# A change to a kernel

A Trainium2 kernel in raw Bass for eight cores. Each change is traced through the code before it is run; then its result is given, and at the end why.

## The inputs

From the reference program:

~~~python
kernel_name = 'mk_prb_d1_jaxref_1024_a08d0b'
def setup_inputs(seed: int = 0):
    np.random.seed(seed)
    _w = jnp.asarray
    def _L0_attn_setup():
        import jax, jax.numpy as jnp
        import numpy as np
        NUM_HEADS = 16
        PAD_ID = 0.0
        key = jax.random.key(seed)
        ks = jax.random.split(key, 9)
        B, T, C = (2, 2048, 1024)
        x = jax.random.normal(ks[0], (B, T, C), dtype=jnp.float32)
        lim = (6.0 / (C + C)) ** 0.5
        def w(k):
            return jax.random.uniform(k, (C, C), dtype=jnp.float32, minval=-lim, maxval=lim)
        def b(k):
            return jax.random.uniform(k, (C,), dtype=jnp.float32)
        return {'x': x, 'wq_w': w(ks[1]), 'wq_b': b(ks[2]), 'wk_w': w(ks[3]), 'wk_b': b(ks[4]), 'wv_w': w(ks[5]), 'wv_b': b(ks[6]), 'wo_w': w(ks[7]), 'wo_b': b(ks[8])}
    _L0_attn_in = _L0_attn_setup()
    def _L0_ffn_setup():
        import jax, jax.numpy as jnp
        import numpy as np
        B, S, D_MODEL, D_HIDDEN = (4, 2048, 1024, 4096)
        def act_quant(x):
            scale = 127.0 / jnp.clip(jnp.max(jnp.abs(x), axis=-1, keepdims=True), 1e-05)
            return jnp.clip(jnp.round(x * scale), -128, 127) / scale
        def weight_quant(w):
            scale = 1.0 / jnp.clip(jnp.mean(jnp.abs(w)), 1e-05)
            return jnp.clip(jnp.round(w * scale), -1, 1) / scale
        def bit_linear(x, w):
            xq = x + jax.lax.stop_gradient(act_quant(x) - x)
            wq = w + jax.lax.stop_gradient(weight_quant(w) - w)
            return jnp.einsum('bsd,hd->bsh', xq, wq)
        def depthwise_conv1d(x_bcl, w, b):
            y = jax.lax.conv_general_dilated(x_bcl, w, window_strides=(1,), padding=[(1, 1)], dimension_numbers=('NCH', 'OIH', 'NCH'), feature_group_count=x_bcl.shape[1])
            return y + b[None, :, None]
        key = jax.random.key(seed)
        ks = jax.random.split(key, 5)
        lim1 = 1.0 / np.sqrt(D_MODEL)
        lim2 = 1.0 / np.sqrt(D_HIDDEN)
        limc = 1.0 / np.sqrt(3.0)
        return {'x': jax.random.normal(ks[0], (B, S, D_MODEL), dtype=jnp.float32), 'w1': jax.random.uniform(ks[1], (D_HIDDEN, D_MODEL), jnp.float32, -lim1, lim1), 'conv_w': jax.random.uniform(ks[2], (D_HIDDEN, 1, 3), jnp.float32, -limc, limc), 'conv_b': jax.random.uniform(ks[3], (D_HIDDEN,), jnp.float32, -limc, limc), 'w2': jax.random.uniform(ks[4], (D_MODEL, D_HIDDEN), jnp.float32, -lim2, lim2)}
    _L0_ffn_in = _L0_ffn_setup()
    _d = {
        "L0_attn_x": _L0_attn_in["x"],
        "L0_attn_wq_w": _L0_attn_in["wq_w"],
        "L0_attn_wq_b": _L0_attn_in["wq_b"],
        "L0_attn_wk_w": _L0_attn_in["wk_w"],
        "L0_attn_wk_b": _L0_attn_in["wk_b"],
        "L0_attn_wv_w": _L0_attn_in["wv_w"],
        "L0_attn_wv_b": _L0_attn_in["wv_b"],
        "L0_attn_wo_w": _L0_attn_in["wo_w"],
        "L0_attn_wo_b": _L0_attn_in["wo_b"],
        "L0_ffn_w1": _L0_ffn_in["w1"],
        "L0_ffn_conv_w": _L0_ffn_in["conv_w"],
        "L0_ffn_conv_b": _L0_ffn_in["conv_b"],
        "L0_ffn_w2": _L0_ffn_in["w2"],
    }
    _x0 = _d["L0_attn_x"]
    _d["L0_attn_x"] = jax.random.normal(jax.random.fold_in(jax.random.key(seed), 1), (8, 2048, 1024), dtype=_x0.dtype)
    del _x0
    return _d
~~~

## The kernel

This version passes the check below. Parts that the changes do not touch are left out, as marked.

~~~python
import numpy as np
import ml_dtypes
from contextlib import ExitStack
import concourse.bass as bass
import concourse.mybir as mybir
from concourse.bass_utils import run_bass_kernel_spmd
from concourse.alu_op_type import AluOpType as OP
F32 = mybir.dt.float32
BF16 = mybir.dt.bfloat16
FP8 = mybir.dt.float8e4
I32 = mybir.dt.int32
RSEED = float(0x5F3759DF)
AF = mybir.ActivationFunctionType
AX = mybir.AxisListType.X
T, C, H, DH, DF = 2048, 1024, 16, 64, 4096
NT = T // 128
NCH = C // 128
NJC = DF // 128
NHP = H // 2
QB = 512
NQB = T // QB
TBS = 512
NTB = T // TBS
M32 = 12582912.0
M64 = 6755399441055744.0
EPS = 1e-5
# ... lines 27 to 29 left out
NP = 5
NB1 = 4
def _build():
    nc = bass.Bass("TRN2", target_bir_lowering=False)
    def din(name, shape, dt=F32):
        return nc.dram_tensor(name, list(shape), dt, kind="ExternalInput").ap()
# ... lines 36 to 45 left out
    out_d = nc.dram_tensor("out", [T, C], F32, kind="ExternalOutput").ap()
    w1q_d = nc.dram_tensor("w1q_stage", [NJC // 2, 128, 2048], FP8, kind="Internal").ap()
    w2q_d = nc.dram_tensor("w2q_stage", [NJC // 2, 128, 2048], FP8, kind="Internal").ap()
    res_d = nc.dram_tensor("res_stage", [T, C], F32, kind="Internal").ap()
    st = ExitStack()
    E = st.enter_context
    semn, cnt = {}, {}
    def sem(name):
        if name not in semn:
            semn[name] = E(nc.semaphore(name))
            cnt[name] = 0
        return semn[name]
    def inc(name, by=1):
        sem(name); cnt[name] += by
        return cnt[name]
    def val(name):
        sem(name); return cnt[name]
    identf = E(nc.sbuf_tensor("identf_s", [128, 128], F32))
    identb = E(nc.sbuf_tensor("identb_s", [128, 128], BF16))
    ones128 = E(nc.sbuf_tensor("ones128_s", [128, 128], F32))
    bqc = E(nc.sbuf_tensor("bqc", [128, 8], F32))
    bkc = E(nc.sbuf_tensor("bkc", [128, 8], F32))
    bvc = E(nc.sbuf_tensor("bvc", [128, 8], F32))
    cws = E(nc.sbuf_tensor("cws", [128, 96], F32))
    cwe = E(nc.sbuf_tensor("cwe_s", [128, 192], F32))
    cbc = E(nc.sbuf_tensor("cbc", [128, 32], F32))
    meff = E(nc.sbuf_tensor("meff", [128, 1], F32))
    meffneg = E(nc.sbuf_tensor("meffneg", [128, 1], F32))
    keep = E(nc.sbuf_tensor("keep", [128, 16], F32))
    negm = E(nc.sbuf_tensor("negm", [128, 16], F32))
    rstd = E(nc.sbuf_tensor("rstd", [128, 16], F32))
    nmr = E(nc.sbuf_tensor("nmr", [128, 16], F32))
    mvar = E(nc.sbuf_tensor("mvar", [128, 2 * 16], F32))
    mvv = mvar.ap().rearrange("p (t k) -> p t k", k=2)
    ln_w = E(nc.sbuf_tensor("ln_w", [128, 4 * 2], F32))
    shc = E(nc.sbuf_tensor("shc", [128, 16], F32))
    bst = E(nc.sbuf_tensor("bst", [128, 2 * 12], F32))
    wsum = E(nc.sbuf_tensor("wsum", [128, 2 * 32], F32))
    sw = E(nc.sbuf_tensor("sw", [128, 2], F32))
    mw = E(nc.sbuf_tensor("mw", [128, 2], F32))
    tiny = E(nc.sbuf_tensor("tiny", [128, 16], F32))
    mx4 = E(nc.sbuf_tensor("mx4", [128, 4], F32))
    rc4 = E(nc.sbuf_tensor("rc4", [128, 4], F32))
    rden = E(nc.sbuf_tensor("rden", [128, 8], F32))
    xqT = E(nc.sbuf_tensor("xqT", [128, NCH * 2048], BF16))
    xqTv = xqT.ap().rearrange("p (c t) -> p c t", c=NCH)
    att = ExitStack()
    A = att.enter_context
    xnT = A(nc.sbuf_tensor("xnT", [128, NCH * 2048], BF16))
    xnTv = xnT.ap().rearrange("p (c t) -> p c t", c=NCH)
    wv_sb = A(nc.sbuf_tensor("wv_sb", [128, 2 * 4096], BF16))
    wqk = A(nc.sbuf_tensor("wqk", [128, 4 * 1024], BF16))
    g_xh = nc.sbuf_tensor("xhead", [128, 8 * 1024], F32); xh = g_xh.__enter__()
    g_xh.__exit__(None, None, None)
    ctx = A(nc.sbuf_tensor("ctx", [128, NCH * 2048], BF16))
    ctxv = ctx.ap().rearrange("p (c t) -> p c t", c=NCH)
    strm = A(nc.sbuf_tensor("strm", [128, 4 * 1024], F32))
    g_z8 = nc.sbuf_tensor("z8", [128, 4 * 1024], FP8); z8 = g_z8.__enter__()
    g_z8.__exit__(None, None, None)
    qbuf = A(nc.sbuf_tensor("qbuf", [128, 2 * 1024], BF16))
    kT = A(nc.sbuf_tensor("kroll", [128, 2 * 2048], BF16))
    kTv = kT.ap().rearrange("p (s t) -> p s t", s=2)
    qz = A(nc.sbuf_tensor("qz", [128, 4 * 1024], BF16))
    v_sb = A(nc.sbuf_tensor("v_sb", [128, NT * H * 65], BF16))
    v_v = v_sb.ap().rearrange("p (t h d) -> p t h d", t=NT, h=H)
    probs = A(nc.sbuf_tensor("probs", [128, NP * 1024], BF16))
    cn = A(nc.sbuf_tensor("cn", [128, 2 * 512], BF16))
    cnv = cn.ap().rearrange("p (s q d) -> p s q d", s=2, q=4)
    psV = A(nc.psum_tensor("psV", [128, 1024], F32))
    psQ = A(nc.psum_tensor("psQ", [128, 1024], F32))
    psS = A(nc.psum_tensor("psS", [128, 2048], F32))
    blk = E(nc.Block())
    def on(engname, fn):
        getattr(blk, engname)(fn)
    def w_src(ch):
        if ch < W1CH:
            r, h = ch // 4, ch % 4
            return w1_d[r * 128:(r + 1) * 128, h * 1024:(h + 1) * 1024]
        return w2_d[(ch - W1CH) * 128:(ch - W1CH + 1) * 128, :]
    NW = W1CH + W2CH
    NIT = NHP * NQB
    NSTEP = NIT * NT
    HS = NT - 5
# ... lines 129 to 153 left out
    for kind, n in strm_items:
        for part in range(parts[kind]):
# ... lines 156 to 158 left out
            if kind == "x" and part == 3:
                ready_x[n] = i
            if kind == "m" and part == 0:
                ready_m = i
        acc += weight[kind]
# ... lines 164 to 170 left out
    for it in range(NIT):
# ... lines 172 to 176 left out
        if it < NIT - 2:
            big.insert(1 if it >= 4 else 0, ("q", it + 2, 0))
        for m, job in enumerate(big):
            due[job] = max(HS + 1, s0 + (0, 4, 8, 10)[m])
# ... lines 181 to 187 left out
    kinds = ["v", "v"]
    cur, nxt = None, 0
    credit = 0.0
    for step in range(HS, NSTEP):
        cap = cap_full if step < 25 * NT else cap_less
        credit = min(credit + cap[step % NT], 4.0)
        while credit > 0.3:
            if cur is None:
                ready = [jb for jb in wait_list if due[jb] <= step]
                if not ready or step < ends[-2] + evac_steps[kinds[-2]]:
                    break
                small = [jb for jb in ready if jb[0] in "txm"]
                cur, nxt = (small or ready)[0], 0
                wait_list.remove(cur)
            step_pieces[step].append((cur, nxt))
            credit -= piece_cost[cur[0]]
            nxt += 1
            if nxt == n_pieces[cur[0]]:
                ends.append(step)
                kinds.append(cur[0])
                cur = None
    assert cur is None and not wait_list, (cur, wait_list)
    first_z = min(i for i in range(NSTEP) for e in step_strm[i] if e[0] == "z")
    done_at = {jb: step for step in range(NSTEP) for jb, p in step_pieces[step]}
    assert done_at[("m", 0, 0)] < first_z and done_at[("x", NT - 1, 1)] < first_z
    assert all(done_at[("q", it, 0)] < it * NT - 2 for it in range(2, NIT))
    assert all(done_at[("k", hp, b)] < hp * 64 + 4 * b - 2 for hp in range(1, NHP) for b in range(4))
    assert all(done_at[("v", ti, q)] < q * 128 + ti - 1 for q in range(1, 4) for ti in range(NT))
    last_piece = {k: n - 1 for k, n in n_pieces.items()}
    step_jobs = {i: [j for j, p in step_pieces[i] if p == last_piece[j[0]]] for i in range(NSTEP)}
# ... lines 218 to 221 left out
    NJOB = len(jobs)
    J_QKV = max(n for n, j in enumerate(jobs) if j[0] in "kqv") + 1
    J_X = max(n for n, j in enumerate(jobs) if j[0] == "x") + 1
# ... lines 225 to 228 left out
    def slot(j):
        n = jidx[j] % 2
        return psQ[:, n * 512:(n + 1) * 512]
    loads = [e for e in strm_items if e[0] in "wxz"]
    lidx = {e: n for n, e in enumerate(loads)}
    def strm_slot(e):
        b = lidx[e] % 4
        return strm[:, b * 1024:(b + 1) * 1024]
    def a_sync(q):
# ... lines 238 to 243 left out
        def z_store(ch):
# ... lines 245 to 247 left out
            if ch < W1CH:
# ... lines 249 to 251 left out
                src = src.rearrange("p (j m) -> p j m", j=4)
            else:
                m = ch - W1CH
                dst = w2q_d[m // 2, :, (m % 2) * 1024:(m % 2 + 1) * 1024]
            q.dma_start(out=dst, in_=src).then_inc(sem(f"wqst{b}"), 16)
        for n, (kind, m) in enumerate(loads):
            b = n % 4
            if n >= 4:
                q.wait_ge(sem("sm_done"), n - 3)
            src = x_d[m * 128:(m + 1) * 128, :] if kind == "x" else w_src(m)
            q.dma_start(out=strm[:, b * 1024:(b + 1) * 1024],
                        in_=src).then_inc(sem(f"sm_l{b}"), 16)
            if n >= 4 and loads[n - 4][0] == "z":
                z_store(loads[n - 4][1])
        for ch in range(NW - 4, NW):
            z_store(ch)
    on("sync", a_sync)
    WQST = 16 * (NW // 4)
    def a_gload(g):
# ... lines 271 to 274 left out
        def dep(instr):
            instr.then_inc(sem("gv"), 1)
            gv[0] += 1
            g.wait_ge(sem("gv"), gv[0])
        def rsqrt(p):
            cols = slice(2 * p, 2 * p + 2)
            ve, y, a, b = (ln_w[:, 2 * k:2 * k + 2] for k in range(4))
            g.wait_ge(sem("ln_v"), 2 * (p + 1))
            dep(g.tensor_scalar(ve, mvv[:, cols, 1], EPS, None, OP.add))
            dep(g.tensor_scalar(y.bitcast(I32), ve.bitcast(I32), -0.5, RSEED, OP.mult, OP.add))
            for r in range(3):
# ... lines 286 to 290 left out
            dep(g.tensor_tensor(rstd[:, cols], y, a, OP.mult))
            dep(g.tensor_scalar(negm[:, cols], mvv[:, cols, 0], -1.0, None, OP.mult))
            g.tensor_tensor(nmr[:, cols], negm[:, cols], rstd[:, cols],
                            OP.mult).then_inc(sem("ln_s"), 1)
# ... lines 295 to 319 left out
    def a_scalar_consts(s):
        s.dma_start(out=identb[:], in_=idb_d[:]).then_inc(sem("cstb"), 16)
        for dst, src in [(bqc[:], bq_d[:]), (bkc[:], bk_d[:])]:
            s.dma_start(out=dst, in_=src).then_inc(sem("cstq"), 16)
    on("scalar", a_scalar_consts)
    CST = 16 * 6
    def a_scalar(s):
        def norm(i):
            if i % 2 == 0:
                s.wait_ge(sem("ln_s"), i // 2 + 1)
            if i >= 2:
                s.wait_ge(sem("ln_t"), 2 * (i - 1))
            b = i % 2
            s.activation(out=qbuf[:, b * 1024:(b + 1) * 1024],
                         in_=xh[:, (i % 8) * 1024:(i % 8 + 1) * 1024],
                         func=AF.Identity, bias=nmr[:, i:i + 1],
                         scale=rstd[:, i:i + 1]).then_inc(sem("ln_x"), 1)
        def tile_evac(i):
            for half in range(2):
                n = 2 * i + half
                s.wait_ge(sem("ln_t"), n + 1)
                s.activation(out=xnTv[:, 4 * half:4 * half + 4, i * 128:(i + 1) * 128],
                             in_=psS[:, 1024 + half * 512:1536 + half * 512].rearrange(
                                 "p (c t) -> p c t", c=4),
                             func=AF.Identity).then_inc(sem("ln_e"), 1)
        def exps(i):
            s.wait_ge(sem("p_s"), i + 1)
            if i >= NP:
                s.wait_ge(sem("p_pv"), i - NP + 1)
            b = 0 if i < HS else i % 2
            s.activation(out=probs[:, (i % NP) * 1024:(i % NP + 1) * 1024],
                         in_=psS[:, b * 1024:(b + 1) * 1024],
                         func=AF.Exp, scale=0.125, bias=-B0).then_inc(sem("p_e"), 1)
# ... lines 353 to 362 left out
    def a_tensor(t):
# ... lines 364 to 377 left out
        def piece(job, p):
            kind, a, b = job
            if p == 0 and jidx[job] >= 2:
                t.wait_ge(sem("pq_ev"), jidx[job] - 1)
            ps = slot(job)
# ... lines 383 to 412 left out
            elif kind == "x":
                t.wait_ge(sem("xq_w"), a + 1)
                for j in range(4):
                    o = (a % 2) * 1024 + (4 * b + j) * 128
                    mm = t.matmul(ps[:, j * 128:(j + 1) * 128], qbuf[:, o:o + 128], identb[:],
                                  start=True, stop=True)
            else:
                t.wait_ge(sem("ws_r"), 1)
                mm = t.matmul(ps[:, 0:2], ones128[:], tiny[:, 2:4], start=True, stop=True)
            if p == last_piece[kind]:
                mm.then_inc(sem("pq_pe"), 1)
        def scores(g):
# ... lines 425 to 430 left out
            elif g > HS:
                t.wait_ge(sem("p_e"), g - 1)
            b = 0 if g < HS else g % 2
            if kc == 0:
                t.wait_ge(sem("pq_ev"), jidx[("q", it, 0)] + 1)
            if it % NQB == 0 and kc % 4 == 0:
                t.wait_ge(sem("pq_ev"), jidx[("k", hp, kc // 4)] + 1)
            for hh in range(2):
# ... lines 439 to 443 left out
        def pv(g):
# ... lines 445 to 449 left out
            for hh in range(2):
                if kc == 0 and it >= 1:
                    t.wait_ge(sem("cn_w"), 2 * (it - 1) + hh + 1)
                for qt in range(4):
                    o = (g % NP) * 1024 + hh * 512 + qt * 128
                    mm = t.matmul(psV[:, hh * 512 + qt * 65:hh * 512 + (qt + 1) * 65],
                                  probs[:, o:o + 128], v_v[:, kc, 2 * hp + hh, :],
                                  start=(kc == 0 and qt == 0), stop=(kc == NT - 1),
                                  skip_group_check=True)
            mm.then_inc(sem("p_pv"), 1)
# ... lines 460 to 479 left out
    def a_vector(v):
# ... lines 481 to 484 left out
        v.wait_ge(sem("p0v"), 2)
        v.tensor_scalar(tiny[:, 1:2], tiny[:, 0:1], 2.0 ** 30, None,
                        OP.mult).then_inc(sem("p0v"), 1)
        v.wait_ge(sem("p0v"), 3)
        v.tensor_scalar(meff[:], tiny[:, 1:2], M64, M32,
                        OP.mult, OP.add).then_inc(sem("p0v"), 1)
        v.wait_ge(sem("p0v"), 4)
        v.tensor_scalar(meffneg[:], meff[:], -1.0, None, OP.mult).then_inc(sem("p0v"), 1)
        v.wait_ge(sem("p0v"), 5)
        dv = [0]
        def dep(instr):
            instr.then_inc(sem("dv"), 1)
            dv[0] += 1
        def stats(i):
            b = i % 8
            c = lambda j, k: bst[:, (i % 2) * 12 + j:(i % 2) * 12 + k]
            xt = xh[:, b * 1024:(b + 1) * 1024]
            v.wait_ge(sem(f"x_l{b}"), 16 * (i // 8 + 1))
            v.bn_stats(c(0, 6), xt[:, 0:512])
            dep(v.bn_stats(c(6, 12), xt[:, 512:1024]))
            v.wait_ge(sem("dv"), dv[0])
            dep(v.bn_aggr(mvar[:, 2 * i:2 * i + 2], c(0, 12)))
            v.wait_ge(sem("dv"), dv[0])
            v.tensor_scalar(keep[:, i:i + 1], xt[:, 0:1], mvar[:, 2 * i:2 * i + 1], 0.0,
                            OP.subtract, OP.not_equal).then_inc(sem("ln_v"), 1)
        def evac(job):
            kind, a, b = job
            ps = slot(job)
            v.wait_ge(sem("pq_pe"), jidx[job] + 1)
            if kind == "k":
                if a >= 2:
                    v.wait_ge(sem("p_s"), 64 * (a - 1))
                v.tensor_scalar(kTv[:, a % 2, b * 512:(b + 1) * 512], ps, bkc[:, a:a + 1], None,
                                OP.add).then_inc(sem("pq_ev"), 1)
            elif kind == "q":
                hp, o = a // NQB, (a % 4) * 1024
                if a == 0:
                    v.wait_ge(sem("qz0"), 1)
                if a >= 4:
                    v.wait_ge(sem("p_s"), NT * (a - 3))
                v.tensor_scalar(qz[0:64, o:o + 512], ps[0:64, :], bqc[0:64, hp:hp + 1], None,
                                OP.add)
                v.tensor_scalar(qz[64:128, o + 512:o + 1024], ps[64:128, :],
                                bqc[64:128, hp:hp + 1], None, OP.add).then_inc(sem("pq_ev"), 1)
            elif kind == "v":
                v.tensor_scalar(v_v[:, a, 4 * b:4 * b + 4, 0:64],
                                ps[:, 0:256].rearrange("p (h d) -> p h d", h=4),
                                keep[:, a:a + 1], None, OP.mult)
                v.tensor_copy(v_v[:, a, 4 * b:4 * b + 4, 64:65],
                              keep[:, a:a + 1].unsqueeze(1).to_broadcast([128, 4, 1])
                              ).then_inc(sem("pq_ev"), 1)
            elif kind == "t":
                hp, qb = a // NQB, a % NQB
                v.tensor_scalar(ctxv[:, hp, qb * 512:(qb + 1) * 512], ps, bvc[:, hp:hp + 1], None,
                                OP.add).then_inc(sem("pq_ev"), 1)
            elif kind == "x":
                v.tensor_copy(xqTv[:, 4 * b:4 * b + 4, a * 128:(a + 1) * 128],
                              ps.rearrange("p (c t) -> p c t", c=4)).then_inc(sem("pq_ev"), 1)
            else:
                v.tensor_scalar(mw[:], ps[:, 0:2], 1.0 / (C * DF), 1e-5,
                                OP.mult, OP.max).then_inc(sem("pq_ev"), 1)
                v.wait_ge(sem("pq_ev"), jidx[job] + 1)
                v.reciprocal(sw[:], mw[:])
                v.tensor_scalar(cws[:], cws[:], mw[:, 0:1], None, OP.mult)
                v.tensor_scalar(cwe[:], cwe[:], mw[:, 0:1], None,
                                OP.mult).then_inc(sem("wmv"), 1)
        def norm(it):
# ... lines 552 to 565 left out
        def strm_wait(e):
            n = lidx[e]
            v.wait_ge(sem(f"sm_l{n % 4}"), 16 * (n // 4 + 1))
        def strm_task(kind, n, part):
# ... lines 570 to 573 left out
            elif kind == "x":
# ... lines 575 to 582 left out
                elif part == 2:
                    v.wait_ge(sem("dv"), dv[0])
                    dep(v.tensor_scalar(tiny[:, 6:7], tiny[:, 5:6], 1e-5, None, OP.max))
                    v.wait_ge(sem("dv"), dv[0])
                    v.tensor_scalar(tiny[:, 7:8], tiny[:, 6:7], 1.0 / 127.0, None, OP.mult)
                    dep(v.reciprocal(tiny[:, 8:9], tiny[:, 6:7]))
                    v.wait_ge(sem("dv"), dv[0])
                    dep(v.tensor_scalar(tiny[:, 9:10], tiny[:, 8:9], 127.0, None, OP.mult))
                else:
                    v.wait_ge(sem("dv"), dv[0])
                    v.tensor_scalar(xt, xt, tiny[:, 9:10], meff[:, 0:1],
                                    OP.mult, OP.add).then_inc(sem("xq_a"), 1)
                    v.wait_ge(sem("xq_a"), 2 * n + 2)
                    if n < 2:
                        v.wait_ge(sem("ln_t"), 2 * NT)
                    else:
                        v.wait_ge(sem("pq_pe"), jidx[("x", n - 2, 1)] + 1)
                    xqv = v.tensor_scalar(qbuf[:, (n % 2) * 1024:(n % 2 + 1) * 1024], xt,
# ... lines 601 to 603 left out
            elif kind == "m":
                v.wait_ge(sem("sm_done"), lidx[("w", NW - 1)] + 1)
                v.reduce_sum(tiny[:, 2:3], wsum[:, 0:W1CH], axis=AX)
                v.reduce_sum(tiny[:, 3:4], wsum[:, W1CH:NW], axis=AX).then_inc(sem("ws_r"), 1)
            else:
                wt = strm_slot((kind, n))
                if part == 0:
                    strm_wait((kind, n))
                    v.wait_ge(sem("wmv"), 1)
                    sc = sw[:, 0:1] if n < W1CH else sw[:, 1:2]
                    v.tensor_scalar(wt, wt, sc, 1.0, OP.mult, OP.min).then_inc(sem("wz"), 1)
                elif part == 1:
                    v.wait_ge(sem("wz"), 2 * n + 1)
                    v.tensor_scalar(wt, wt, -1.0, meff[:, 0:1],
                                    OP.max, OP.add).then_inc(sem("wz"), 1)
                else:
                    v.wait_ge(sem("wz"), 2 * n + 2)
                    if n < 4:
                        v.wait_ge(sem("pq_pe"), J_X)
                    else:
                        v.wait_ge(sem(f"wqst{n % 4}"), 16 * (n // 4))
                    v.tensor_scalar(z8[:, (n % 4) * 1024:(n % 4 + 1) * 1024], wt,
                                    meffneg[:, 0:1], None, OP.add, saturate=False).then_inc(
                                        sem("wqv"), 1)
                    v.engine_nop().then_inc(sem("sm_done"), 1)
        for i in range(NT + 4):
            if i < NT:
                stats(i)
            if i == 4:
                v.wait_ge(sem("cstq"), 16 * 2)
            if 3 <= i:
                for job in head_after[i - 3]:
                    evac(job)
        v.wait_ge(sem("cst"), CST)
        for i in range(HS, NSTEP):
            it, s = divmod(i, NT)
            if s == 1 and it >= 1:
                norm(it - 1)
            for kind, n, part in step_strm[i]:
                strm_task(kind, n, part)
            for job in step_jobs[i]:
                evac(job)
        norm(NIT - 1)
        evac(("t", NIT - 1, 0))
    on("vector", a_vector)
    att.close()
    psA = E(nc.psum_tensor("psA", [128, 2048], F32))
    psC = E(nc.psum_tensor("psC", [128, 1536], F32))
    psX = E(nc.psum_tensor("psX", [128, 512], F32))
    NHR = 52
    NHQ = 4
    NB2 = 6
    LAG = 6
    NPAIR = (NTB - 1) * NJC
    NM2 = NPAIR + NJC
    g_wo = nc.sbuf_tensor("wo_bf", [128, 8 * 1024], BF16); wo_bf = g_wo.__enter__()
    g_wo.__exit__(None, None, None)
    hq = E(nc.sbuf_tensor("hq", [128, NHQ * 512], BF16))
    w2q_sb = E(nc.sbuf_tensor("w2q_sb", [128, NB2 * 2048], FP8))
    xarea = E(nc.sbuf_tensor("xarea", [128, 4 * 1024], F32))
    xb = xarea[:, 0:3 * 1024]
    bob = xarea[:, 3 * 1024:4 * 1024]
    xo = xarea
    w1q_sb = E(nc.sbuf_tensor("w1q_sb", [128, NB1 * 2048], FP8))
    ab = E(nc.sbuf_tensor("ab", [128, 4 * 512], F32))
    u_sb = E(nc.sbuf_tensor("u_sb", [128, 3 * 512], F32))
    shb_sb = E(nc.sbuf_tensor("shb_sb", [128, 512], F32))
    h_act = E(nc.sbuf_tensor("h_act", [128, NHR * 512], F32))
    amw = E(nc.sbuf_tensor("amw", [128, 2 * 512], F32))
    dg = amw[:, 512:1024]
    edge = E(nc.sbuf_tensor("edge", [128, NJC * 6], F32))
    def mbank(g):
        return psC[:, (g % 3) * 512:(g % 3) * 512 + 512]
    def gbank(k, j):
        if k == 2 * NTB - 1:
            return psX[:, 0:512] if j == 3 else psC[:, j * 512:(j + 1) * 512]
        return psA[:, j * 512:(j + 1) * 512]
    def h_slot(g):
        return (g + 16) % NHR
    def h_unit(r):
        if r >= NPAIR:
            o = h_slot(r) * 512
            return h_act[:, o:o + 512]
        tb, half, p = r // 32, (r % 32) // 16, r % 16
        o = h_slot(tb * NJC + 2 * p) * 512
        return h_act[:, o:o + 1024].rearrange("p (j t) -> p j t", j=2)[
            :, :, half * 256:(half + 1) * 256]
    def shb_unit(r):
        if r >= NPAIR:
            return shb_sb[:]
        half = (r % 32) // 16
        return shb_sb[:, half * 256:(half + 1) * 256].unsqueeze(1).to_broadcast([128, 2, 256])
    def hq_unit(r):
        o = (r % NHQ) * 512
        if r >= NPAIR:
            return hq[:, o:o + 512]
        return hq[:, o:o + 512].rearrange("p (j t) -> p j t", j=2)
    def w2_load_of(r):
        return r if r < NPAIR else NPAIR + (r - NPAIR) // 2
    def w2_step_after(n):
        return n + 1 if n < NPAIR else NPAIR + 2 * (n - NPAIR) + 2
    NW2 = NPAIR + NJC // 2
    def p5_gload(g):
        g.wait_ge(sem("pq_pe"), J_QKV)
        for cc in range(NCH):
            g.dma_start(out=wo_bf[:, cc * 1024:(cc + 1) * 1024],
                        in_=wo_d[cc * 128:(cc + 1) * 128, :]).then_inc(sem("pj_wo"), 16)
            inc("pj_wo", 16)
    on("gpsimd", p5_gload)
    PJWO = val("pj_wo")
    def p5_gpsimd(g):
        g.wait_ge(sem("pj_bob"), 16)
        for ti in range(NT):
# ... lines 717 to 721 left out
        for r in range(NM2):
            g.wait_ge(sem("f_chs"), min(r // NJC, NTB - 1) + 1)
            if r >= 2:
                g.wait_ge(sem("f_q"), r - 1)
            g.tensor_tensor(h_unit(r), h_unit(r), shb_unit(r), OP.mult).then_inc(sem("f_qa"), 1)
    on("gpsimd", p5_gpsimd)
    def p5_scalar(s):
# ... lines 729 to 731 left out
        def center_tap(tb, jc):
# ... lines 733 to 737 left out
            if g >= 3:
                s.wait_ge(sem("f_si"), g - 2)
            lo, hi = (1 if tb >= 1 else 0), (511 if 1 <= tb < NTB - 1 else 512)
            if tb >= 1:
                e = jc * 6 + 2 * tb - 2
# ... lines 743 to 750 left out
        def silu_one(tb, jc):
            g = tb * NJC + jc
            s.wait_ge(sem("f_cv"), g + 1)
            if g >= NHR:
                tp, jp = divmod(g - NHR, NJC)
                s.wait_ge(sem("f_q"), 32 * tp + 16 + jp // 2 + 1)
            o = h_slot(g) * 512
            s.activation(out=h_act[:, o:o + 512], in_=u_sb[:, (g % 3) * 512:(g % 3 + 1) * 512],
                         func=AF.Silu, bias=cbc[:, jc:jc + 1]).then_inc(sem("f_si"), 1)
        def abs_one(tb, jc):
            g = tb * NJC + jc
            s.wait_ge(sem("f_si"), g + 1)
            if g >= 4:
                s.wait_ge(sem("f_am"), g // 2 - 1)
            o = h_slot(g) * 512
            s.activation(out=ab[:, (g % 4) * 512:(g % 4 + 1) * 512], in_=h_act[:, o:o + 512],
                         func=AF.Abs).then_inc(sem("f_ab"), 1)
        def scale_rows(tb):
            s.wait_ge(sem("f_chb"), tb + 1)
            if tb >= 1:
                s.wait_ge(sem("f_qa"), tb * NJC)
            s.activation(out=shb_sb[:], in_=psX[:, 0:512],
                         func=AF.Identity).then_inc(sem("f_chs"), 1)
        NG = NTB * NJC
        for g in range(NG + 3):
            tb, jc = divmod(g, NJC)
            if 1 <= tb < NTB and jc == 5:
                scale_rows(tb - 1)
            if g < NG:
# ... lines 780 to 786 left out
    def p5_tensor(t):
        def proj(ti):
            for co in range(2):
                n = ti * 2 + co
                if n >= 4:
                    t.wait_ge(sem("pj_ev"), n - 3)
                for cc in range(NCH):
                    mm = t.matmul(psA[:, (n % 4) * 512:(n % 4) * 512 + 512],
                                  ctxv[:, cc, ti * 128:(ti + 1) * 128],
                                  wo_bf[:, cc * 1024 + co * 512:cc * 1024 + (co + 1) * 512],
                                  start=(cc == 0), stop=(cc == NCH - 1))
                mm.then_inc(sem("pj_o"), 1)
        def mm1(tb, jc):
            g = tb * NJC + jc
            n, b = g // 2, (g // 2) % NB1
            t.wait_ge(sem(f"f_w1l{b}"), 16 * (n // NB1 + 1))
            o = b * 2048 + (g % 2) * 128
            if g >= 3:
                t.wait_ge(sem("f_cv"), g - 2)
            for cc in range(NCH):
                mm = t.matmul(mbank(g),
                              w1q_sb[:, o + cc * 256:o + cc * 256 + 128],
                              xqTv[:, cc, tb * 512:tb * 512 + 512],
                              start=(cc == 0), stop=(cc == NCH - 1))
            if tb == 0:
                if jc >= 1:
                    t.wait_ge(sem("f_e"), jc)
                for cc in range(NCH):
                    halo = xqT[:, cc * 2048 + 511:cc * 2048 + 511 + 1536].rearrange(
                        "p (b w) -> p b w", b=3)[:, :, 0:2]
                    mm = t.matmul(psX[:, jc * 6:jc * 6 + 6],
                                  w1q_sb[:, o + cc * 256:o + cc * 256 + 128],
                                  halo, start=(cc == 0), stop=(cc == NCH - 1))
            mm.then_inc(sem("f_m1"), 1)
        def mm2_one(k, r, j, jc, col):
            o = (r % NHQ) * 512 + col
            w = (w2_load_of(r) % NB2) * 2048 + (jc % 2) * 1024 + (j % 2) * 512
            return t.matmul(gbank(k, j), hq[:, o:o + 128], w2q_sb[:, w:w + 512],
                            start=(jc == 0), stop=(jc == NJC - 1))
        def w2_wait(r):
            n = w2_load_of(r)
            t.wait_ge(sem(f"f_w2l{n % NB2}"), 16 * (n // NB2 + 1))
        def mm2_pair(r):
            k, p = r // 16, r % 16
            t.wait_ge(sem("f_q"), r + 1)
            w2_wait(r)
            if p in (0, 15):
                for j in range(4):
                    if p == 0 and k >= 1:
                        t.wait_ge(sem("f_fin"), 4 * (k - 1) + j + 1)
                    for m in range(2):
                        mm = mm2_one(k, r, j, 2 * p + m, m * 256 + (j // 2) * 128)
                    if p == 15 and j < 3:
                        mm.then_inc(sem("f_bk"), 1)
            else:
                for m in range(2):
                    for j in range(4):
                        mm = mm2_one(k, r, j, 2 * p + m, m * 256 + (j // 2) * 128)
            mm.then_inc(sem("f_m2"), 1)
        def chain_max(tb):
            t.wait_ge(sem("f_cha"), tb + 1)
            if tb >= 1:
                t.wait_ge(sem("f_chs"), tb)
            for j in range(4):
                mm = t.transpose(psX[:, j * 128:(j + 1) * 128],
                                 amw[:, j * 128:(j + 1) * 128], identf[:])
            mm.then_inc(sem("f_cht"), 1)
        def chain_rows(tb):
            t.wait_ge(sem("f_chd"), 4 * (tb + 1))
            for j in range(4):
                mm = t.matmul(psX[:, j * 128:(j + 1) * 128], ones128[:],
                              dg[:, j * 128:(j + 1) * 128], start=True, stop=True)
            mm.then_inc(sem("f_chb"), 1)
        t.wait_ge(sem("p_e"), NSTEP)
        mm1(0, 0)
        j_t = ("t", NIT - 1, 0)
        t.wait_ge(sem("pq_ev"), jidx[j_t] - 1)
        t.wait_ge(sem("cn_w"), 2 * NIT)
        for j in range(4):
            mm = t.matmul(slot(j_t)[:, j * 128:(j + 1) * 128], cnv[:, (NIT - 1) % 2, j, :],
                          identb[:], start=True, stop=True)
        mm.then_inc(sem("pq_pe"), 1)
        mm1(0, 1)
        t.wait_ge(sem("pq_ev"), NJOB)
        t.wait_ge(sem("pj_wo"), PJWO)
        for ti in range(NT):
            proj(ti)
            for jc in (2 * ti + 2, 2 * ti + 3):
                if jc < NJC:
                    mm1(0, jc)
        for tb in range(1, NTB):
            for jc in range(NJC):
                mm1(tb, jc)
                r = (tb - 1) * NJC + jc - LAG
                if r == 0:
                    t.wait_ge(sem("pj_ev"), 2 * NT)
                if r >= 0:
                    mm2_pair(r)
                if jc == 3:
                    chain_max(tb - 1)
                if jc == 4:
                    chain_rows(tb - 1)
        for r in range(NPAIR - LAG, NPAIR):
            mm2_pair(r)
            if r == NPAIR - 3:
                chain_max(NTB - 1)
            if r == NPAIR - 1:
                chain_rows(NTB - 1)
        t.wait_ge(sem("f_chs"), NTB)
        t.wait_ge(sem("f_cv"), NTB * NJC)
        k6, k7 = 2 * NTB - 2, 2 * NTB - 1
        for jc in range(NJC - 4):
            r = NPAIR + jc
            t.wait_ge(sem("f_q"), r + 1)
            w2_wait(r)
            for j in range(4):
                if jc == 0:
                    t.wait_ge(sem("f_fin"), 4 * (k6 - 1) + j + 1)
                mm2_one(k6, r, j, jc, (j // 2) * 128)
            for j in range(4):
                mm = mm2_one(k7, r, j, jc, 256 + (j // 2) * 128)
            mm.then_inc(sem("f_m2"), 1)
        for jc in range(NJC - 4, NJC):
            t.wait_ge(sem("f_q"), NPAIR + jc + 1)
            w2_wait(NPAIR + jc)
        for k, col in ((k6, 0), (k7, 256)):
            for j in range(4):
                for jc in range(NJC - 4, NJC):
                    mm = mm2_one(k, NPAIR + jc, j, jc, col + (j // 2) * 128)
                mm.then_inc(sem("f_bk"), 1)
    on("tensor", p5_tensor)
    def p5_vector(v):
        v.wait_ge(sem("wmv"), 1)
        def evac(ti):
            b = ti % 3
            for co in range(2):
                n = ti * 2 + co
                v.wait_ge(sem("pj_o"), n + 1)
                v.wait_ge(sem("pj_xb"), ti + 1)
                dst = xb[:, b * 1024 + co * 512:b * 1024 + (co + 1) * 512]
                v.tensor_tensor(dst, psA[:, (n % 4) * 512:(n % 4) * 512 + 512], dst,
                                OP.add).then_inc(sem("pj_ev"), 1)
        def conv(tb, jc):
            g = tb * NJC + jc
            ub = g % 3
            ps = mbank(g)
            ua = u_sb[:, ub * 512:(ub + 1) * 512]
            if tb == 0:
                v.wait_ge(sem("f_m1"), g + 1)
                v.tensor_tensor(edge[:, jc * 6:jc * 6 + 6], psX[:, jc * 6:jc * 6 + 6],
                                cwe[:, jc * 6:jc * 6 + 6], OP.mult).then_inc(sem("f_e"), 1)
            v.wait_ge(sem("f_c1"), g + 1)
            v.scalar_tensor_tensor(ua[:, 1:512], ps[:, 0:511], cws[:, jc * 3:jc * 3 + 1],
                                   ua[:, 1:512], OP.mult, OP.add).then_inc(sem("f_o2"), 1)
            v.wait_ge(sem("f_o2"), g + 1)
            tap3 = v.scalar_tensor_tensor(ua[:, 0:511], ps[:, 1:512],
                                          cws[:, jc * 3 + 2:jc * 3 + 3],
                                          ua[:, 0:511], OP.mult, OP.add)
            if tb >= 1:
                tap3.then_inc(sem("f_cv"), 1)
            else:
                tap3.then_inc(sem("f_o3"), 1)
                v.wait_ge(sem("f_o3"), g + 1)
                v.wait_ge(sem("f_e"), jc + 1)
                v.tensor_tensor(ua[:, 511:512], ua[:, 511:512],
                                edge[:, jc * 6 + 1:jc * 6 + 2], OP.add).then_inc(sem("f_cv"), 1)
        def amax(tb, p):
            n = tb * 16 + p
            v.wait_ge(sem("f_ab"), 2 * n + 2)
            pair = ab[:, (n % 2) * 1024:(n % 2 + 1) * 1024]
            if p == 0:
                if tb >= 1:
                    v.wait_ge(sem("f_chb"), tb)
                v.tensor_copy(amw[:], pair).then_inc(sem("f_am"), 1)
            else:
                v.wait_ge(sem("f_am"), n)
                v.tensor_tensor(amw[:], amw[:], pair, OP.max).then_inc(sem("f_am"), 1)
        def amax_fold(tb):
            v.wait_ge(sem("f_am"), 16 * tb + 16)
            v.tensor_tensor(amw[:, 0:512], amw[:, 0:512], amw[:, 512:1024],
                            OP.max).then_inc(sem("f_cha"), 1)
        def chain(tb):
            v.wait_ge(sem("f_cht"), tb + 1)
            v.reduce_max(mx4[:], psX[:, 0:512].rearrange("p (j t) -> p j t", j=4),
                         axis=AX).then_inc(sem("f_v"), 1)
            v.wait_ge(sem("f_v"), 4 * tb + 1)
            v.tensor_scalar(mx4[:], mx4[:], 1e-5, None, OP.max).then_inc(sem("f_v"), 1)
            v.wait_ge(sem("f_v"), 4 * tb + 2)
            v.reciprocal(rc4[:], mx4[:]).then_inc(sem("f_v"), 1)
            v.tensor_scalar(shc[:, tb * 4:tb * 4 + 4], mx4[:], 1.0 / 127.0, mw[:, 1:2],
                            OP.mult, OP.mult).then_inc(sem("f_v"), 1)
            v.wait_ge(sem("f_v"), 4 * tb + 4)
            for j in range(4):
                v.tensor_scalar(dg[:, j * 128:(j + 1) * 128], identf[:], rc4[:, j:j + 1],
                                127.0, OP.mult, OP.mult).then_inc(sem("f_chd"), 1)
        def rnd(r):
            v.wait_ge(sem("f_qa"), r + 1)
            if r >= NHQ:
                v.wait_ge(sem("f_m2"), r - NHQ + 1)
            v.tensor_scalar(hq_unit(r), h_unit(r), meff[:, 0:1], meffneg[:, 0:1],
                            OP.add, OP.add).then_inc(sem("f_q"), 1)
        def finals(k):
            tb, half = k // 2, k % 2
            for j in range(4):
                if k >= 2 * NTB - 2:
                    v.wait_ge(sem("f_bk"), 3 * (2 * NTB - 2) + 4 * (k % 2) + j + 1)
                elif j < 3:
                    v.wait_ge(sem("f_bk"), 3 * k + j + 1)
                else:
                    v.wait_ge(sem("f_m2"), 16 * (k + 1))
                b = (k % 2) * 2 + j // 2
                if j % 2 == 0:
                    v.wait_ge(sem(f"f_xl{b}"), 16 * (k // 2 + 1))
                ti = tb * 4 + half * 2 + j // 2
                osl = xo[:, b * 1024 + (j % 2) * 512:b * 1024 + (j % 2) * 512 + 512]
                v.scalar_tensor_tensor(osl, gbank(k, j), shc[:, ti:ti + 1], osl,
                                       OP.mult, OP.add).then_inc(sem("f_fin"), 1)
        for ti in range(NT):
            for jc in (2 * ti, 2 * ti + 1):
                conv(0, jc)
                if jc >= 5 and jc % 2 == 1:
                    amax(0, (jc - 5) // 2)
            evac(ti)
        for tb in range(1, NTB):
            for jc in range(NJC):
                if jc == 21:
                    finals(2 * tb - 2)
                if jc == 5 and tb >= 2:
                    finals(2 * tb - 3)
                r = (tb - 1) * NJC + jc - LAG + 1
                if r >= 0:
                    rnd(r)
                conv(tb, jc)
                if jc == 0:
                    amax(tb - 1, 14)
                if jc == 2:
                    amax(tb - 1, 15)
                    amax_fold(tb - 1)
                if jc == 3:
                    chain(tb - 1)
                if jc >= 5 and jc % 2 == 1:
                    amax(tb, (jc - 5) // 2)
        for r in range(NPAIR - LAG + 1, NPAIR):
            rnd(r)
            if r == NPAIR - LAG + 1:
                amax(NTB - 1, 14)
            if r == NPAIR - LAG + 2:
                amax(NTB - 1, 15)
                amax_fold(NTB - 1)
            if r == NPAIR - 3:
                chain(NTB - 1)
        finals(2 * NTB - 3)
        for jc in range(NJC):
            rnd(NPAIR + jc)
        finals(2 * NTB - 2)
        finals(2 * NTB - 1)
    on("vector", p5_vector)
    def p5_sync(q):
        def x_load(ti):
            b = ti % 3
            if ti >= 3:
                q.wait_ge(sem(f"pj_st{b}"), 16 * (ti // 3))
            q.dma_start(out=xb[:, b * 1024:(b + 1) * 1024],
                        in_=x_d[ti * 128:(ti + 1) * 128, :]).then_inc(sem(f"pj_xl{b}"), 16)
        def res_store(ti):
            b = ti % 3
            q.wait_ge(sem("pj_ev"), 2 * ti + 2)
            q.dma_start(out=res_d[ti * 128:(ti + 1) * 128, :],
                        in_=xb[:, b * 1024:(b + 1) * 1024]).then_inc(sem(f"pj_st{b}"), 16)
            inc(f"pj_st{b}", 16)
        def w1_load(n):
            b = n % NB1
            if n >= NB1:
                q.wait_ge(sem("f_m1"), 2 * (n - NB1) + 2)
            q.dma_start(out=w1q_sb[:, b * 2048:(b + 1) * 2048],
                        in_=w1q_d[n % (NJC // 2)]).then_inc(sem(f"f_w1l{b}"), 16)
        def w2_load(n):
            if n >= NB2:
                q.wait_ge(sem("f_m2"), w2_step_after(n - NB2))
            q.dma_start(out=w2q_sb[:, (n % NB2) * 2048:(n % NB2 + 1) * 2048],
                        in_=w2q_d[n % 16]).then_inc(sem(f"f_w2l{n % NB2}"), 16)
        def xr_load(k):
            for m in range(2):
                b = (k % 2) * 2 + m
                if k >= 2:
                    q.wait_ge(sem(f"f_st{b}"), 16 * (k // 2))
                ti = 2 * k + m
                q.dma_start(out=xo[:, b * 1024:(b + 1) * 1024],
                            in_=res_d[ti * 128:(ti + 1) * 128, :]).then_inc(sem(f"f_xl{b}"), 16)
        def out_store(k):
            for m in range(2):
                b = (k % 2) * 2 + m
                ti = 2 * k + m
                q.wait_ge(sem("f_fin"), 4 * k + 2 * m + 2)
                q.dma_start(out=out_d[ti * 128:(ti + 1) * 128, :],
                            in_=xo[:, b * 1024:(b + 1) * 1024]).then_inc(sem(f"f_st{b}"), 16)
                inc(f"f_st{b}", 16)
        q.wait_ge(sem("pq_pe"), J_QKV)
        q.dma_start(out=bob, in_=bob_d[:]).then_inc(sem("pj_bob"), 16)
        for ti in range(3):
            x_load(ti)
        q.wait_ge(sem("wqv"), NW)
        for b in range(4):
            q.wait_ge(sem(f"wqst{b}"), WQST)
        for n in range(NB1):
            w1_load(n)
        for ti in range(NT):
            res_store(ti)
            w1_load(ti + NB1)
            if ti >= 1 and ti + 2 < NT:
                x_load(ti + 2)
        q.wait_ge(sem("pj_o"), 2 * NT)
        NW1 = NTB * NJC // 2
        for i in range(NJC, NTB * NJC):
            n = i // 2 + NB1
            if i % 2 == 1 and n < NW1:
                w1_load(n)
            if NJC <= i < NJC + NB2:
                w2_load(i - NJC)
            if i == NJC + 4:
                for b in range(3):
                    q.wait_ge(sem(f"pj_st{b}"), val(f"pj_st{b}"))
                xr_load(0)
                xr_load(1)
            r = i - NJC - LAG
            if r >= 0:
                w2_load(r + NB2)
                k = r // 16
                if k >= 1 and r % 16 == 3:
                    out_store(k - 1)
                if k >= 1 and r % 16 == 10 and k + 1 < 2 * NTB - 2:
                    xr_load(k + 1)
        for n in range(NPAIR - LAG + NB2, NW2):
            w2_load(n)
            if n == NPAIR + NB2 + 1:
                out_store(2 * NTB - 3)
                xr_load(2 * NTB - 2)
            if n == NPAIR + NB2 + 6:
                xr_load(2 * NTB - 1)
        out_store(2 * NTB - 2)
        out_store(2 * NTB - 1)
        for b in range(4):
            q.wait_ge(sem(f"f_st{b}"), val(f"f_st{b}"))
    on("sync", p5_sync)
    st.close()
    return nc
_NC_CACHE = [None]
def kernel(L0_attn_x, L0_attn_wq_w, L0_attn_wq_b, L0_attn_wk_w, L0_attn_wk_b,
           L0_attn_wv_w, L0_attn_wv_b, L0_attn_wo_w, L0_attn_wo_b,
           L0_ffn_w1, L0_ffn_conv_w, L0_ffn_conv_b, L0_ffn_w2):
    f32 = lambda a: np.ascontiguousarray(np.asarray(a, dtype=np.float32))
    x = f32(L0_attn_x)
    def colswizzle(w, nb, bw):
        wt = np.asarray(w, dtype=np.float32).T
        return np.ascontiguousarray(
            wt.reshape(8, 128, nb, bw).transpose(2, 1, 0, 3).reshape(nb, 128, 8 * bw))
    wq_t = colswizzle(L0_attn_wq_w, 8, 128)
    wk_t = colswizzle(L0_attn_wk_w, 8, 128)
    wv_t = colswizzle(L0_attn_wv_w, 4, 256)
    wo_t = f32(np.asarray(L0_attn_wo_w).T)
# ... lines 1147 to 1154 left out
    cwe = f32(np.tile(cw.reshape(128, 32, 3)[:, :, (0, 2)], (1, 1, 3)).reshape(128, 192))
    ones128 = np.ones((128, 128), dtype=np.float32)
    identf = np.eye(128, dtype=np.float32)
    identb = np.eye(128, dtype=ml_dtypes.bfloat16)
    if _NC_CACHE[0] is None:
        _NC_CACHE[0] = _build()
    nc = _NC_CACHE[0]
# ... lines 1162 to 1170 left out
~~~

## The check

Each version is built for the chip and then run in the instruction-level simulator with its race detector on. The run must end, and the outputs must be finite and agree with the reference within bounds. A version can fail by a data race, a semaphore race, a deadlock, NaN or inf, wrong values, a read of memory that it has not written, or a refusal by the build. The simulator fills memory that was never written with NaN and refuses most reads of bytes that still belong to an earlier tile.

## Change 1, to the kernel above

~~~diff
--- before.py
+++ after.py
@@ -654,8 +654,20 @@
     NHQ = 4
     NB2 = 6
     LAG = 6
+    LAG_END = 10
     NPAIR = (NTB - 1) * NJC
     NM2 = NPAIR + NJC
+    R_END = NPAIR - LAG_END
+    step_at, nr = {}, 0
+    for g in range(NJC + LAG, NTB * NJC):
+        if g // NJC < NTB - 1 or g % NJC not in (8, 14, 20, 26):
+            step_at[g] = nr
+            nr += 1
+    assert nr == R_END
+    step_at[NTB * NJC] = R_END
+    NPT = 12
+    m1_after = [range(2 + (5 * ti + 1) // 2, 2 + (5 * ti + 6) // 2) for ti in range(NPT)]
+    assert m1_after[NPT - 1].stop == NJC
     g_wo = nc.sbuf_tensor("wo_bf", [128, 8 * 1024], BF16); wo_bf = g_wo.__enter__()
     g_wo.__exit__(None, None, None)
     hq = E(nc.sbuf_tensor("hq", [128, NHQ * 512], BF16))
@@ -869,39 +881,51 @@
         mm1(0, 1)
         t.wait_ge(sem("pq_ev"), NJOB)
         t.wait_ge(sem("pj_wo"), PJWO)
-        for ti in range(NT):
+        for ti in range(NPT):
             proj(ti)
-            for jc in (2 * ti + 2, 2 * ti + 3):
-                if jc < NJC:
-                    mm1(0, jc)
+            for jc in m1_after[ti]:
+                mm1(0, jc)
         for tb in range(1, NTB):
             for jc in range(NJC):
+                if tb == 1 and NPT + jc < NT:
+                    proj(NPT + jc)
                 mm1(tb, jc)
-                r = (tb - 1) * NJC + jc - LAG
+                r = step_at.get(tb * NJC + jc)
                 if r == 0:
                     t.wait_ge(sem("pj_ev"), 2 * NT)
-                if r >= 0:
+                if r is not None:
                     mm2_pair(r)
                 if jc == 3:
                     chain_max(tb - 1)
                 if jc == 4:
                     chain_rows(tb - 1)
-        for r in range(NPAIR - LAG, NPAIR):
+        for r in range(R_END, NPAIR):
             mm2_pair(r)
-            if r == NPAIR - 3:
+            if r == R_END + 4:
                 chain_max(NTB - 1)
-            if r == NPAIR - 1:
+            if r == R_END + 6:
                 chain_rows(NTB - 1)
         t.wait_ge(sem("f_chs"), NTB)
         t.wait_ge(sem("f_cv"), NTB * NJC)
         k6, k7 = 2 * NTB - 2, 2 * NTB - 1
-        for jc in range(NJC - 4):
+        for jc in range(2):
             r = NPAIR + jc
             t.wait_ge(sem("f_q"), r + 1)
             w2_wait(r)
             for j in range(4):
+                mm2_one(k7, r, j, jc, 256 + (j // 2) * 128)
+        for jc in range(2):
+            r = NPAIR + jc
+            for j in range(4):
                 if jc == 0:
                     t.wait_ge(sem("f_fin"), 4 * (k6 - 1) + j + 1)
+                mm = mm2_one(k6, r, j, jc, (j // 2) * 128)
+            mm.then_inc(sem("f_m2"), 1)
+        for jc in range(2, NJC - 4):
+            r = NPAIR + jc
+            t.wait_ge(sem("f_q"), r + 1)
+            w2_wait(r)
+            for j in range(4):
                 mm2_one(k6, r, j, jc, (j // 2) * 128)
             for j in range(4):
                 mm = mm2_one(k7, r, j, jc, 256 + (j // 2) * 128)
@@ -1001,21 +1025,24 @@
                 osl = xo[:, b * 1024 + (j % 2) * 512:b * 1024 + (j % 2) * 512 + 512]
                 v.scalar_tensor_tensor(osl, gbank(k, j), shc[:, ti:ti + 1], osl,
                                        OP.mult, OP.add).then_inc(sem("f_fin"), 1)
-        for ti in range(NT):
-            for jc in (2 * ti, 2 * ti + 1):
+        for ti in range(NPT + 1):
+            for jc in (m1_after[ti - 1] if ti >= 1 else range(2)):
                 conv(0, jc)
                 if jc >= 5 and jc % 2 == 1:
                     amax(0, (jc - 5) // 2)
-            evac(ti)
+            if ti < NPT:
+                evac(ti)
         for tb in range(1, NTB):
             for jc in range(NJC):
                 if jc == 21:
                     finals(2 * tb - 2)
                 if jc == 5 and tb >= 2:
                     finals(2 * tb - 3)
-                r = (tb - 1) * NJC + jc - LAG + 1
-                if r >= 0:
+                r = step_at.get(tb * NJC + jc + 1)
+                if r is not None:
                     rnd(r)
+                if tb == 1 and NPT + jc < NT:
+                    evac(NPT + jc)
                 conv(tb, jc)
                 if jc == 0:
                     amax(tb - 1, 14)
@@ -1026,17 +1053,19 @@
                     chain(tb - 1)
                 if jc >= 5 and jc % 2 == 1:
                     amax(tb, (jc - 5) // 2)
-        for r in range(NPAIR - LAG + 1, NPAIR):
+        for r in range(R_END + 1, NPAIR):
             rnd(r)
-            if r == NPAIR - LAG + 1:
+            if r == R_END + 1:
                 amax(NTB - 1, 14)
-            if r == NPAIR - LAG + 2:
+            if r == R_END + 4:
                 amax(NTB - 1, 15)
                 amax_fold(NTB - 1)
-            if r == NPAIR - 3:
+            if r == R_END + 6:
                 chain(NTB - 1)
+        rnd(NPAIR)
+        rnd(NPAIR + 1)
         finals(2 * NTB - 3)
-        for jc in range(NJC):
+        for jc in range(2, NJC):
             rnd(NPAIR + jc)
         finals(2 * NTB - 2)
         finals(2 * NTB - 1)
@@ -1090,9 +1119,13 @@
             q.wait_ge(sem(f"wqst{b}"), WQST)
         for n in range(NB1):
             w1_load(n)
+        n = NB1
         for ti in range(NT):
             res_store(ti)
-            w1_load(ti + NB1)
+            units = m1_after[ti].start if ti < NPT else NJC
+            while 2 * (n - NB1) + 2 <= units:
+                w1_load(n)
+                n += 1
             if ti >= 1 and ti + 2 < NT:
                 x_load(ti + 2)
         q.wait_ge(sem("pj_o"), 2 * NT)
@@ -1108,15 +1141,15 @@
                     q.wait_ge(sem(f"pj_st{b}"), val(f"pj_st{b}"))
                 xr_load(0)
                 xr_load(1)
-            r = i - NJC - LAG
-            if r >= 0:
+            r = step_at.get(i)
+            if r is not None:
                 w2_load(r + NB2)
                 k = r // 16
                 if k >= 1 and r % 16 == 3:
                     out_store(k - 1)
                 if k >= 1 and r % 16 == 10 and k + 1 < 2 * NTB - 2:
                     xr_load(k + 1)
-        for n in range(NPAIR - LAG + NB2, NW2):
+        for n in range(R_END + NB2, NW2):
             w2_load(n)
             if n == NPAIR + NB2 + 1:
                 out_store(2 * NTB - 3)
~~~

### Trace

1. The hunks, in order.
 - Constants: LAG_END=10, R_END=86, a map `step_at` from unit g to mm2 pair r, NPT=12, `m1_after`.
 - Tensor: proj (psA banks n%4) is spread over 12 rounds plus tb=1 jc 0..3. The pair index comes from `step_at`. The tail loop, chain positions and k6/k7 opening are rearranged (psX, f_fin, f_m2).
 - Vector: conv/evac rounds follow `m1_after`. rnd uses `step_at.get(g+1)`. The tail is moved, with rnd(96) and rnd(97) before finals(5).
 - Sync: w1_load gets a `while`, and w2_load/out_store/xr_load follow `step_at`.

2. The map by hand. g runs 38..127, which is 90 values. In tb=3 the values g=104, 110, 116, 122 are skipped, leaving 86, so `assert nr == R_END` holds.
 - g=38 gives r=0, and g=101 gives 63.
 - g=103 gives 65, 105 gives 66, 111 gives 71, 115 gives 75, 117 gives 76.
 - g=121 gives 80, 127 gives 85, 128 gives 86.

3. m1_after starts at 2, 5, 7, 10, 12, 15, 17, 20, 22, 25, 27, 30 and stops at 32, so its assert holds. Tensor runs proj(0), mm1 2,3,4, proj(1), mm1 5,6. Vector runs conv 0,1, evac(0), conv 2,3,4, evac(1). Could proj overrun a bank? `t.wait_ge(sem("pj_ev"), n - 3)` gives proj(2), n=4 and 5, the values 1 and 2, which are evac(0)'s. For the last trip, proj(15), n=31 needs 28, which is evac(13) at tb=1 jc=1, ahead of conv(1,1). mm1(1,3) needs f_cv 33, which is conv(1,0). No cycle here.

4. Does w1_load still supply each pair?
 - ti=0 loads n=4, ti=1 n=5, ti=2 n=6, and ti=3 n=7 and 8 (8 and 10 <= 10).
 - ti=11 loads 17 and 18, and ti=12 loads 19. After that 34 > 32 stops the loop, so n=4..19 is covered once.
 - The later loop begins at i=33 with n=20.
 - mm1(0,9) after proj(2) needs pair 4, loaded after res_store(0). mm1(1,6), g=38, needs pair 19, loaded after res_store(12), whose evac(12) is at vector jc=0.

 Each f_m1 target is at most `units`, and those units precede proj(ti) on the tensor queue. This closes.

5. psA passes from proj to mm2 at r=0, g=38. `t.wait_ge(sem("pj_ev"), 2 * NT)` needs evac(15), at vector jc=3. The xarea slots are refilled at i=36 after all pj_st values. These follow evac(15), and evac(15) waited for pj_xb 16, so the bob reads are covered if pj_xb marks their end (its gpsimd lines are left out).

6. The vector queue in tb=3, where the map slips. At jc=5 `finals(2 * tb - 3)` is finals(3), which needs pair 63 and therefore rnd(63). That rnd is issued at g=100, since step_at[101]=63. This one is met in time.

7. At jc=21, g=117, the unchanged lines `if jc == 21: finals(2 * tb - 2)` run finals(4), ahead of that trip's rnd. Which pair does it need? For k=4, j=0 it waits `f_bk` >= 3*4+0+1 = 13. The f_bk increments come from pairs with p==15 and j<3: r=15, 31, 47 and 63 make 12, so the 13th comes from r=79. Later f_bk increments are in the k6/k7 tail, further on in the same tensor queue.

8. What has vector rounded by then? The last rnd before finals(4) is at g=116 with step_at[117] = 76, checked as 79 values (38..116) less the three skipped 104, 110, 116. So f_q is at most 77. At g=115, step_at.get(116) is None and no rnd runs. Pair 79 begins with `t.wait_ge(sem("f_q"), r + 1)`, which is 80. Pair 77 already needs 78.

9. Could another engine raise f_q? In the printed code its only increment is in rnd, on vector. rnd(77), rnd(78) and rnd(79) sit behind finals(4) on the same queue: the first is at g=117 itself (step_at[118]=77), the others at g=118 and 119. Tensor stops at pair 77 on f_q 78 and vector stops in finals(4) on f_bk 13. Each waits for the other. The old code had, at jc=20, r = 64+20-6+1 = 79, which satisfied the wait exactly. The four skips take three units of that lead away before jc=21. This is a certain cycle on every schedule.

10. A second wait of the same kind. silu(116) has g >= 52, and g-52=64 gives tp=2, jp=0, so it waits f_q >= 64+16+0+1 = 81. center_tap(119) waits f_si >= 117, which is silu(116). conv(119) waits f_c1 120, which center_tap presumably raises (that line is left out). rnd(80) would come at vector g=120, since step_at[121]=80, after conv(119). Even with finals(4) moved, this chain would probably close into a cycle. The old rnd(80) was at g=117.

11. The tail, briefly. rnd(90) needs f_m2 87. chain_max follows pair 90, and its fold follows rnd(90). chain follows rnd(92), which pair 92 needs before chain_rows, so the order is consistent. rnd(96) and rnd(97) need f_m2 93 and 94, which do not depend on finals(5). k7 opens on psC and psX after f_cv 128 and f_chs 4, and k6 opens psA under f_fin. In both openings the first matmul of each bank has jc==0 as start. The Trainium skill's PSUM page says such a flag clears the whole bank on the written quadrants. Each gbank is a whole 512-column bank, so no sibling group is disturbed.

12. Sync cannot break the cycle. w2_load(r+NB2) waits on f_m2 only. The pairs stuck at 77 have their weights, because w2_load(77) needs f_m2 72.

13. Weighing. Steps 3 to 5 find no earlier race or missing data in the printed lines. The first fault met is finals(4) at g=117: it needs f_bk 13 from pair 79, while only rnd up to 76 has been issued. The silu slot wait stands behind it as a probable second cycle. The forecast is a deadlock, with vector, tensor and then the rest waiting.

Verdict before the run: it deadlocks (chance of passing: 2 in 100).

### Result

The version deadlocked.

~~~text
DeadlockException: Deadlock detected!
simulate(): machine quiescent with 5 timeline(s) still parked — deadlock:
  Core 0: DVE waits for PE, PE waits for DVE.
  Core 0: DVE is stuck at I-18687 (EventSemaphore, just before kernel.py:1026): f_bk (Sem182) is 12 and must be >= 13. PE I-16906 (Matmult, kernel.py:836) would add 1, but comes 43 instructions after I-16863, where PE is stuck; 13 more instructions would add to it.
  Core 0: PE is stuck at I-16863 (EventSemaphore, just before kernel.py:836): f_q (Sem157) is 77 and must be >= 78. DVE I-18699 (TensorScalarPtr, kernel.py:1010) would add 1, but comes 12 instructions after I-18687, where DVE is stuck; 50 more instructions would add to it.
  Core 0: ACT is stuck at I-14162 (EventSemaphore, just before kernel.py:770): f_q (Sem157) is 77 and must be >= 81. DVE I-18699 (TensorScalarPtr, kernel.py:1010) would add 1, but comes 12 instructions after I-18687, where DVE is stuck; 50 more instructions would add to it.
  Core 0: PL is stuck at I-12858 (EventSemaphore, just before kernel.py:738): f_q (Sem157) is 77 and must be >= 78. DVE I-18699 (TensorScalarPtr, kernel.py:1010) would add 1, but comes 12 instructions after I-18687, where DVE is stuck; 50 more instructions would add to it.
  Core 0: SP is stuck at I-19354 (EventSemaphore, just before kernel.py:1095): f_m2 (Sem176) is 77 and must be >= 78. PE I-16872 (Matmult, kernel.py:836) would add 1, but comes 9 instructions after I-16863, where PE is stuck; 46 more instructions would add to it.
~~~

## Trying a fix

Steps 7 to 9 found it: DVE holds at f_bk 12 of 13, PE at f_q 77 of 78. ACT's 81 is step 10's silu slot wait. The skips 8, 14, 20, 26 start too early; moving them past jc 21 serves both waits, where moving finals alone would not.

~~~diff
--- before.py
+++ after.py
@@ -661,5 +661,5 @@
     step_at, nr = {}, 0
     for g in range(NJC + LAG, NTB * NJC):
-        if g // NJC < NTB - 1 or g % NJC not in (8, 14, 20, 26):
+        if g // NJC < NTB - 1 or g % NJC not in (22, 25, 28, 31):
             step_at[g] = nr
             nr += 1
~~~

Four skips still give 86 pairs. Now step_at[117] is 79, so rnd(79) precedes finals(4). step_at[119] is 80 and step_at[122] is 82, so rnd(80) comes before conv(119), and rnd(81) before conv(121); later silu waits keep at least that margin. The tail still starts at pair 86. The left-out ACT order, and the tail and shared bytes that the first run never reached, remain the risk. Chance of passing: 85 in 100.

The patched version passed the check.

The pass confirms that moving the four skips is enough in the simulator; the patched version was not run on a chip. It cures the fault: no wait was added and all 86 pairs remain. It gives up the wide spread: the skips were six units apart and are now three apart, all in the last ten units. That moving `finals` alone would fail was not run and rests on the left-out line that raises f_c1. Tying `finals` to its pair would need the slot waits served too.

## Why change 1 failed

A queue cannot pass its own unmet wait, so the increment that ends a wait must not lie behind that wait, directly or through another engine. Before the change the pair index grew by one in every unit, so the fixed trip of `finals` always came just after the `rnd` that it needed. A chip would hang too; the Trainium skill's page on debugging hangs names unsatisfiable semaphore waits as a cause.

The trace in hindsight. Steps 7 to 9 decided it, and the message confirms their counts.

Step 7 is false where it says "Later f_bk increments are in the k6/k7 tail". Pair 95 also has p==15 and adds three; pair 79's three, those three and the tail's eight make the 14 still missing.

Step 10's second cycle rests on left-out `center_tap` lines. The result confirms ACT's slot wait, but not a separate cycle. By the count, moving `finals` alone would leave `rnd(80)` behind `conv(119)` (not run). The patched version lacks this, since `rnd(80)` comes at g=118.

Step 5 rests on left-out gpsimd lines for bob.

To carry over. When a change thins or delays the steps of a software pipeline, recompute which step has been issued at every trip number that was left fixed, and compare it with the semaphore counts waited for there, slot-reuse waits on other engines included.
